# A change to a kernel

A Trainium2 kernel in raw Bass. Each change is traced through the code before it is run; then its result is given, and at the end why.

## The inputs

From the reference program:

~~~python
kernel_name = 'mk_decoder_preln_d1_seqx_r8_bbc4b0'
~~~

The reference program's inputs, by name, type and shape:

~~~text
x: float32 [4, 256, 256]
ctx_2048: float32 [4, 256, 256]
L0_attn_Wq: float32 [256, 2048]
L0_attn_Wk: float32 [256, 2048]
L0_attn_Wv: float32 [256, 2048]
L0_attn_Wo: float32 [2048, 256]
L0_attn_bo: float32 [256]
L0_ffn_gate_weight: float32 [64, 256]
L0_ffn_Wg: float32 [64, 176, 256]
L0_ffn_Wu: float32 [64, 176, 256]
L0_ffn_Wd: float32 [64, 256, 176]
L0_ffn_Sg: float32 [352, 256]
L0_ffn_Su: float32 [352, 256]
L0_ffn_Sd: float32 [256, 352]
~~~

## The kernel

This version passes the check below. Parts that the changes do not touch are left out, as marked.

~~~python
from contextlib import ExitStack
import concourse.bass as bass
from concourse import mybir
ALU = mybir.AluOpType
ACT = mybir.ActivationFunctionType
AX = mybir.AxisListType
F32 = mybir.dt.float32
F32R = mybir.dt.float32r
BF16 = mybir.dt.bfloat16
I32 = mybir.dt.int32
U32 = mybir.dt.uint32
P = 128
QUAD = 32
# ... lines 14 to 17 left out
B, S, D = 4, 256, 256
T = B * S
TILES = T // P
KT = D // P
INNER = 2048
HEAD = 64
GROUP = 512
GROUPS = INNER // GROUP
PAIRS = GROUP // P
TB = S // P
XH = 8
XD = D // XH
XSCALE = 1.0 / float(XD) ** 0.5
# ... lines 31 to 33 left out
TOPK = 6
# ... lines 35 to 41 left out
PRING = 4
# ... lines 43 to 45 left out
class Chain:
    def __init__(self, eng, sem):
        self.eng, self.sem, self.n, self.off = eng, sem, 0, None
    def link(self, ins):
        ins.then_inc(self.sem, 1)
        self.n += 1
        self.eng.wait_ge(self.sem, self.n if self.off is None else self.off + self.n)
    def enter(self, i, first, per):
        self.off, self.per = (i - first) * per, per
# ... lines 55 to 57 left out
def at_least(eng, sem, value):
    if not isinstance(value, int) or value > 0:
        eng.wait_ge(sem, value)
def one(t, i):
    if isinstance(i, int):
        return t[:, i, :]
    return t[:, bass.ds(i, 1), :].rearrange("p a n -> p (a n)")
def col(t, i):
    return t[:, i:i + 1] if isinstance(i, int) else t[:, bass.ds(i, 1)]
def decoder_layer(nc, x_in, ctx_in, wq_in, wk_in, wv_in, wo_in, bo_in, gate_in, wgu_in, wd_in, sgu_in, sd_in, out):
    ctx = ExitStack()
    with ctx:
        def sb(name, shape, dt=F32):
            return ctx.enter_context(nc.sbuf_tensor(name, shape, dt))
        def sem(name):
            return ctx.enter_context(nc.semaphore(name))
        ctx_rows = ctx_in.rearrange("b d n -> (b d) n")
        h_rows = nc.dram_tensor("h_rows", (T, D), F32, kind="Internal").ap()
        q_rows = nc.dram_tensor("q_rows", (T, D), F32, kind="Internal").ap()
        y_rows = nc.dram_tensor("y_rows", (Y_ROWS + E, D), F32, kind="Internal").ap()
        ps = ctx.enter_context(nc.psum_tensor("ps", [P, 8, BANK], F32))
        ident = sb("ident", [P, P])
# ... lines 80 to 88 left out
        eps_t = sb("eps_t", [P, 1])
        bo_row = sb("bo_row", [1, D])
        x_s = sb("x_s", [P, TILES, D])
        xn_s = sb("xn_s", [P, TILES, D])
        stats = sb("stats", [P, TILES, 6])
# ... lines 94 to 100 stand in the diff
        wgu_s = sb("wgu_s", [P, RING, KT * 2 * M])
        wd_s = sb("wd_s", [MHP, RING, 2 * D])
        slot_of = sb("slot_of", [P, TILES, PAD_E], BF16)
        vals = sb("vals", [P, TILES, PAD_E, VALS], BF16)
        vals_now = sb("vals_now", [P, 2, TILES, CAP], BF16)
# ... lines 106 to 111 left out
        PART = KT * GROUP
# ... lines 113 to 115 left out
        xT_hi = sa("xT_hi", [P, KT, T], F32R)
        xT_lo = sa("xT_lo", [P, KT, T], F32R)
# ... lines 118 to 126 left out
        cross_memory = ExitStack()
        ctx.enter_context(cross_memory)
        def sc_(name, shape, dt=F32):
            return cross_memory.enter_context(nc.sbuf_tensor(name, shape, dt))
        q_raw = sc_("q_raw", [3 * XD, 2, XH // 2, D])
# ... lines 132 to 138 stand in the diff
        mx = sc_("mx", [P, PRING, 2])
        nmx = sc_("nmx", [P, PRING, 2])
        psm = sc_("psm", [P, PRING, 2])
        prs = sc_("prs", [P, PRING, 2])
        cross_memory.close()
        xnT = sb("xnT", [P, KT, T])
# ... lines 145 to 159 left out
        hT_j = sb("hT_j", [P, 2, KT, P])
# ... lines 161 to 172 left out
        xeT = sb("xeT", [P, 2, KT, CAP])
        he_a = sb("he_a", [CAP, 2, M])
        heT = sb("heT", [MHP, 2, 2, CAP])
        y_t = [sb(f"y_t{i}", [P, TOPK * D]) for i in range(2)]
        ysum = sb("ysum", [P, 2, D])
        over_s = sb("over_s", [E, D])
        names = """bo_loaded ctx_loaded gate_loaded sgu_loaded sd_loaded
            consts zeros_ready y_zeroed dve_step pool_step act_step
# ... lines 181 to 187 stand in the diff
            oe_made oe_moved over_made out_ready out_stored over_loaded""".split()
        s = {n: sem(n) for n in names}
        wgu_loaded = [sem(f"wgu_loaded{i}") for i in range(RING)]
        wd_loaded = [sem(f"wd_loaded{i}") for i in range(RING)]
        gathered = [sem(f"gathered{i}") for i in range(RING)]
# ... lines 193 to 198 stand in the diff
        block = ctx.enter_context(nc.Block())
        TURNS = E // RING
        XT = 4
        PJ = [0, 1]
        KV = 2
        HO = 4
        AT = 6
        AO = 7
        SB = [0, 1, 2, 3]
# ... lines 208 to 213 stand in the diff
        NPROJ = len(PROJ)
        NQ = 2 * PAIRS
        WQ, WK, WV, WO = range(4)
        def w_split(g, part):
            return g * 4 + part + 1
# ... lines 219 to 226 left out
        def _(sp):
            for j in range(TILES):
                sp.dma_start(x_s[:, j, :], x_in[j * P:(j + 1) * P, :]).then_inc(x_loaded[j], 16)
            sp.dma_start(bo_row[:, :], bo_in).then_inc(s["bo_loaded"], 16)
            def load_group(g):
                cols = slice(g * GROUP, (g + 1) * GROUP) if isinstance(g, int) else bass.ds(g * GROUP, GROUP)
                for part, src in enumerate((wq_in, wk_in, wv_in)):
                    at_least(sp, s["w_lo_ready"], w_split(g - 1, part))
                    sp.dma_start(w_raw[:, part, :].rearrange("p (k n) -> p k n", k=KT),
                                 src[:, cols].rearrange("(k p) n -> p k n", p=P)).then_inc(w_loaded[part], 16)
                at_least(sp, s["w_lo_ready"], w_split(g - 1, WO))
# ... lines 238 to 245 stand in the diff
            sp.wait_ge(s["pads_ready"], 1)
            sp.dma_start(sd_s[0:MH, :, :], sd_in).then_inc(s["sd_loaded"], 16)
            sp.wait_ge(s["zeros_ready"], 1)
            for j in range(TILES):
                for i in range(2):
                    rows = P * TOPK // 2
                    sp.dma_start(y_rows[(2 * j + i) * rows:(2 * j + i + 1) * rows, :].rearrange("(p k) n -> p (k n)", p=P),
                                 zeros[:, :]).then_inc(s["y_zeroed"], 16)
            def load_expert(e, turn, i, before):
                if before:
                    sp.wait_ge(s["gu_made"], e - RING + 1)
                sp.dma_start(wgu_s[:, i, :], wgu_in[e] if isinstance(e, int) else
                             wgu_in[bass.ds(e, 1)].rearrange("a p n -> (a p) n")).then_inc(wgu_loaded[i], 16)
                if before:
                    sp.wait_ge(s["oe_made"], e - RING + 1)
                sp.dma_start(wd_s[0:MH, i, :], wd_in[e] if isinstance(e, int) else
                             wd_in[bass.ds(e, 1)].rearrange("a p n -> (a p) n")).then_inc(wd_loaded[i], 16)
            for i in range(RING):
                load_expert(i, 0, i, False)
            with sp.Fori(2, GROUPS) as g:
                load_group(g)
            def load_heads(raw, src, b, half, loaded):
                rows = slice(b * S, (b + 1) * S) if isinstance(b, int) else bass.ds(b * S, S)
                heads = src[rows, :].rearrange("(c h p) n -> p c h n", c=2, p=XD)
                for part in range(3):
                    sp.dma_start(raw[part * XD:(part + 1) * XD, half, :, :], heads[:, half, :, :]).then_inc(loaded[half], 16)
# ... lines 272 to 290 stand in the diff
            with sp.Fori(1, TURNS) as r:
                for i in range(RING):
                    load_expert(r * RING + i, r, i, True)
            for i in range(RING):
                sp.wait_ge(scattered[i], 16 * TURNS)
            sp.dma_start(over_s[:, :], y_rows[Y_ROWS:Y_ROWS + E, :]).then_inc(s["over_loaded"], 16)
            for j in range(TILES):
                if j >= 2:
                    sp.wait_ge(s["out_ready"], j - 1)
                sp.dma_start(y_t[j % 2][:, :], y_rows[j * P * TOPK:(j + 1) * P * TOPK, :].rearrange(
                    "(p k) n -> p (k n)", k=TOPK)).then_inc(y_loaded[j % 2], 16)
                if j >= 1:
                    sp.wait_ge(s["out_ready"], j)
                    sp.dma_start(out[(j - 1) * P:j * P, :], x_s[:, j - 1, :]).then_inc(s["out_stored"], 16)
            sp.wait_ge(s["out_ready"], TILES)
            sp.dma_start(out[(TILES - 1) * P:T, :], x_s[:, TILES - 1, :]).then_inc(s["out_stored"], 16)
            sp.wait_ge(s["out_stored"], 16 * TILES)
        @block.gpsimd
        def _(pool):
            chain = Chain(pool, s["pool_step"])
            link = chain.link
            link(pool.memset(ident[:, :], 0.0))
            pool.affine_select(out=ident[:, :], in_=ident[:, :], compare_op=ALU.not_equal, fill=1.0, base=0,
# ... lines 314 to 318 left out
            def split(g, part):
                pool.wait_ge(s["w_hi_ready"], w_split(g, part))
                pool.tensor_tensor(w_lo[:, part, :], w_raw[:, part, :], w_hi[:, part, :].bitcast(F32),
                                   ALU.subtract).then_inc(s["w_lo_ready"], 1)
# ... lines 323 to 350 left out
                      allow_small_or_imprecise_dtypes=True).then_inc(s["consts"], 1)
            pool.iota(vals[:, :, 0:E, 1], pattern=[[P, TILES], [0, E]], base=0, channel_multiplier=0,
                      allow_small_or_imprecise_dtypes=True).then_inc(s["consts"], 1)
            pool.memset(slot_of[:, :, :], -1.0).then_inc(s["consts"], 1)
# ... lines 355 to 373 stand in the diff
                    pool.wait_ge(s["xT_moved"], TILES)
                    src = (xnT[:, :, (j0 + i) * P:(j0 + i + 1) * P] if isinstance(j0, int)
                           else xnT[:, :, bass.ds((j0 + i) * P, P)])
                    pool.tensor_copy(hT_j[:, i, :, :], src).then_inc(s["hT_staged"], 1)
            stage_tokens(0)
            with pool.Fori(1, TILES // 2) as half:
                stage_tokens(half * 2)
            bound = pool.alloc_register()
            def gather(e, turn, i):
# ... lines 383 to 386 left out
                pool.indirect_dma_start(xe[:, i, :], None, h_rows, bass.IndirectOffsetOnAxis(ap=src_now[:, i:i + 1], axis=0),
                                        bounds_check=bound, oob_is_err=False).then_inc(gathered[i], 16)
            def scatter(e, i):
# ... lines 390 to 392 left out
                pool.indirect_dma_start(y_rows, bass.IndirectOffsetOnAxis(ap=dst_now[:, i:i + 1], axis=0), oe[:, i, :], None,
# ... lines 394 to 396 left out
            def turn(r, last=False):
                for i in range(RING):
                    scatter(r * RING + i, i)
                    if not last:
                        gather(r * RING + i + RING, r + 1, i)
            turn(0)
            with pool.Fori(1, TURNS - 1) as r:
# ... lines 404 to 406 left out
        def _(act):
            def root(n):
                act.wait_ge(s["var_ready"], n)
                nc.scalar.activation(std[:, :], mv[:, :, 1], ACT.Sqrt, bias=eps_t[:, 0:1]).then_inc(s["std_ready"], 1)
            def move_transposed(rows, first, to):
                for c in rows:
                    act.wait_ge(s["xT_made"], first + c + 1)
                    nc.scalar.copy(to[:, :, 2 * c * P:(2 * c + 2) * P].rearrange("p k (i n) -> p k i n", i=2),
                                   ps[:, XT + c, :].rearrange("p (i k n) -> p k i n", i=2, k=KT)).then_inc(s["xT_moved"], 1)
            def split(g, part):
                act.wait_ge(w_loaded[part], g * 16 + 16)
                part_free(act, g, part)
                nc.scalar.copy(w_hi[:, part, :], w_raw[:, part, :]).then_inc(s["w_hi_ready"], 1)
# ... lines 420 to 423 left out
            def high_heads(N, t):
                act.wait_ge(s["aT_made"], N * TB + t + 1)
                at_least(act, s["attn_made"], (N - 1) * TB + t + 1)
                nc.scalar.copy(aT_hi[:, :, t * P:(t + 1) * P],
                               ps[:, AT, :].rearrange("p (a n) -> p a n", a=PAIRS)).then_inc(s["aT_hi_ready"], 1)
            def move_projection(g, n):
# ... lines 430 to 440 left out
                else:
                    ins = nc.scalar.copy(v_s[:, t, :, 0:HEAD], src.rearrange("p (a n) -> p a n", a=2 * PAIRS))
                ins.then_inc(s["proj_moved"], 1)
            def attend(g, first=False, last=False):
                for n in range(NPROJ):
                    move_projection(g, n)
                    if first and n == 1:
                        move_transposed(range(TILES // 4, TILES // 2), 0, xT_hi)
                    if n in (2, 3) and not first:
# ... lines 450 to 455 left out
                    if n == NQ + 4 * TB - 1 and not last:
                        split(g + 1, WQ)
            attend(0, first=True)
            with act.Fori(1, GROUPS - 1) as g:
                attend(g)
            attend(GROUPS - 1, last=True)
            for t in range(TB):
                high_heads(GROUPS * B - 1, t)
            root(2)
            def high_parts(b, half):
                n = b * 2 + half
                for loaded, st, raw, ready in ((k_loaded, k_st, k_raw, "k_hi_ready"), (q_loaded, q_st, q_raw, "q_hi_ready")):
# ... lines 468 to 501 stand in the diff
            nc.scalar.activation(sc[:, :, :], lg[:, :, :], ACT.Exp).then_inc(s["lg_exped"], 1)
            def shared(j0):
                for i in range(2):
                    act.wait_ge(s["sh_gu_made"], j0 + i + 1)
# ... lines 506 to 509 left out
                    nc.scalar.copy(sh_T[:, i, :, :], ps[0:MHP, 2, :].rearrange("p (k n) -> p k n", k=MSP)).then_inc(s["shT_moved"], 1)
            shared(0)
            with act.Fori(1, TILES // 2) as half:
                shared(half * 2)
            act.wait_ge(s["overT_made"], 1)
            nc.scalar.copy(w_overT[:, :], ps[0:E, 6:8, :].rearrange("p a n -> p (a n)")).then_inc(s["overT_moved"], 1)
# ... lines 516 to 519 left out
            def move_heT(e, i):
                act.wait_ge(s["heT_made"], e + 1)
                at_least(act, s["oe_made"], e - 1)
                nc.scalar.copy(heT[:, i % 2, :, :], ps[0:MHP, 3, 0:2 * CAP].rearrange("p (k n) -> p k n", k=2)).then_inc(s["heT_moved"], 1)
            def move_oe(e, turn, i):
                act.wait_ge(s["oe_made"], e + 1)
                if not isinstance(turn, int) or turn > 0:
                    act.wait_ge(scattered[i], turn * 16)
                nc.scalar.copy(dst_now[:, i:i + 1], col(dst_f, e))
# ... lines 529 to 532 left out
            def turn(r, last=False):
                for i in range(RING):
                    e = r * RING + i
                    if not last or i < RING - 2:
                        silu(e + 2, i)
                    if not last or i < RING - 1:
# ... lines 539 to 541 left out
            with act.Fori(1, TURNS - 1) as r:
# ... lines 543 to 545 left out
        def _(dve):
# ... lines 547 to 550 left out
            def layer_stats(n):
# ... lines 552 to 561 left out
                link(nc.vector.reciprocal(rstd[:, :], std[:, :]))
                for j in range(TILES):
                    nc.vector.tensor_scalar(xn_s[:, j, :], x_s[:, j, :], mv[:, j, 0:1], rstd[:, j:j + 1],
                                            ALU.subtract, ALU.mult).then_inc(s["xn_ready"], 1)
            layer_stats(1)
            for c in range(TILES // 2):
                dve.wait_ge(s["xT_moved"], c + 1)
                cols = slice(2 * c * P, (2 * c + 2) * P)
                nc.vector.tensor_tensor(xT_lo[:, :, cols].rearrange("p k (i n) -> p k i n", i=2),
                                        ps[:, XT + c, :].rearrange("p (i k n) -> p k i n", i=2, k=KT),
                                        xT_hi[:, :, cols].bitcast(F32).rearrange("p k (i n) -> p k i n", i=2),
                                        ALU.subtract).then_inc(s["xT_lo_ready"], 1)
            dve.wait_ge(s["bo_spread"], 1)
            dve.wait_ge(s["xn_ready"], TILES)
# ... lines 576 to 579 left out
            def lay_kv(N):
# ... lines 581 to 583 left out
                for h in range(2):
                    r = slice(h * HEAD, (h + 1) * HEAD)
                    ins = nc.vector.tensor_copy(kv_s[r, :, h, :], kv[r, :, h * (HEAD + 1):(h + 1) * (HEAD + 1)])
                ins.then_inc(s["kv_laid"], 1)
            def norm_heads(N, t):
# ... lines 589 to 593 left out
                nc.vector.reciprocal(inverse, ho[:, :, :, HEAD:HEAD + 1]).then_inc(s["rn_ready"], 1)
                dve.wait_ge(s["rn_ready"], n + 1)
                at_least(dve, s["aT_made"], n - TB + 1)
                for c in range(2):
                    ins = nc.vector.scalar_tensor_tensor(out=a_s[:, t, c * PAIRS:(c + 1) * PAIRS, :],
                                                         in0=inverse[:, c].broadcast_to([P, PAIRS, HEAD]), scalar=1.0 / FLOOR,
                                                         in1=ho[:, c, :, 0:HEAD], op0=ALU.min, op1=ALU.mult)
                ins.then_inc(s["heads_normed"], 1)
            def low_heads(N, t):
                dve.wait_ge(s["aT_hi_ready"], N * TB + t + 1)
                cols = slice(t * P, (t + 1) * P)
                nc.vector.tensor_tensor(aT_lo[:, :, cols], ps[:, AT, :].rearrange("p (a n) -> p a n", a=PAIRS),
                                        aT_hi[:, :, cols].bitcast(F32), ALU.subtract).then_inc(s["aT_lo_ready"], 1)
            def add_attention(N, b):
                dve.wait_ge(s["attn_made"], (N + 1) * TB)
                xs = x_s[:, 2 * b:2 * b + 2, :].rearrange("p a n -> p (a n)")
                at_least(dve, s["attn_added"], N)
                nc.vector.tensor_tensor(xs, xs, ps[:, AO, :], ALU.add).then_inc(s["attn_added"], 1)
# ... lines 612 to 619 left out
            def attend(g, first=False):
                if not first:
# ... lines 622 to 625 left out
            attend(0, first=True)
            with dve.Fori(1, GROUPS) as g:
                attend(g)
            finish(GROUPS * B - 1, B - 1, False)
            dve.wait_ge(s["attn_added"], GROUPS * B)
            layer_stats(2)
            def add_cross(b, half):
# ... lines 633 to 677 stand in the diff
            wide = [P, TILES, E]
            def spread(t):
                return t.rearrange("p (j a) -> p j a", a=1).broadcast_to(wide)
            link(nc.vector.tensor_reduce(tmx[:, :], lp, AX.X, ALU.max))
            nc.vector.tensor_tensor(lg[:, :, :], lp, spread(tmx[:, :]), ALU.subtract).then_inc(s["lg_ready"], 1)
            dve.wait_ge(s["lg_exped"], 1)
            link(nc.vector.tensor_reduce(tmx[:, :], sc[:, :, :], AX.X, ALU.add))
            link(nc.vector.reciprocal(tmx[:, :], tmx[:, :]))
            link(nc.vector.tensor_tensor(sc[:, :, :], sc[:, :, :], spread(tmx[:, :]), ALU.mult))
            link(nc.vector.tensor_reduce(flat(gsc), flat(sc).rearrange("p (c n) -> p c n", n=E // NG), AX.X, ALU.max))
# ... lines 688 to 701 left out
            link(nc.vector.tensor_tensor(flat(tmp).rearrange("p (c n) -> p c n", n=E // NG),
                                         flat(sc).rearrange("p (c n) -> p c n", n=E // NG),
                                         flat(gm).rearrange("p (c a) -> p c a", a=1).broadcast_to([P, TILES * NG, E // NG]),
                                         ALU.mult))
# ... lines 706 to 713 left out
            for n in range(TOPK):
# ... lines 715 to 719 left out
                link(nc.vector.scalar_tensor_tensor(out=rank1[:, :, :], in0=oh[:, :, :], scalar=float(n + 1),
                                                    in1=rank1[:, :, :], op0=ALU.mult, op1=ALU.add))
            nc.vector.tensor_scalar(mask_b[:, :, :], rank1[:, :, :], 0.0, None, ALU.is_gt).then_inc(s["mask_ready"], 1)
            link(nc.vector.tensor_scalar(mask[:, :, :], rank1[:, :, :], 0.0, None, ALU.is_gt))
            link(nc.vector.tensor_tensor(w_te[:, :, :], tmp[:, :, :], mask[:, :, :], ALU.mult))
            nc.vector.tensor_copy(vals[:, :, 0:E, 2], rank1[:, :, :])
            link(nc.vector.tensor_copy(vals[:, :, 0:E, 3], w_te[:, :, :]))
            link(nc.vector.tensor_tensor(ra[:, :, :], w_te[:, :, :], vals[:, :, 0:E, 3], ALU.subtract))
            link(nc.vector.tensor_copy(vals[:, :, 0:E, 4], ra[:, :, :]))
            link(nc.vector.tensor_tensor(ra[:, :, :], ra[:, :, :], vals[:, :, 0:E, 4], ALU.subtract))
# ... lines 730 to 737 left out
            link(nc.vector.tensor_tensor(rb[:, :, :], rb[:, :, :], mask[:, :, :], ALU.mult))
# ... lines 739 to 741 left out
            nc.vector.scalar_tensor_tensor(out=w_over[:, :, :], in0=pos[:, :, :], scalar=float(CAP - 1),
                                           in1=w_te[:, :, :], op0=ALU.is_ge, op1=ALU.mult).then_inc(s["over_ready"], 1)
# ... lines 744 to 751 left out
            def tables(e, i):
# ... lines 753 to 762 left out
                nc.vector.scalar_tensor_tensor(out=dst_f[:, two], in0=row_of[:, :], scalar=slot_is_own[:, 0:1],
                                               in1=dst_base[:, two], op0=ALU.mult, op1=ALU.add).then_inc(s["tab_moved"], 1)
            def move_xeT(e, i, wait_used=False):
# ... lines 766 to 768 left out
                nc.vector.tensor_copy(xeT[:, i % 2, :, :].rearrange("p k n -> p (k n)"),
                                      ps[:, 2, 0:KT * CAP]).then_inc(s["xeT_moved"], 1)
            def mult(e, i):
                dve.wait_ge(s["silu_done"], e + 1)
                at_least(dve, s["heT_made"], e - 1)
                nc.vector.tensor_tensor(he[:, i % 2, :, 0:MH], he_a[:, i % 2, :].rearrange("p (k n) -> p k n", k=2),
                                        ps[0:CAP, i % 2, M:2 * M].rearrange("p (k n) -> p k n", k=2),
                                        ALU.mult).then_inc(s["he_ready"], 1)
            def shared(j0):
                for i in range(2):
                    dve.wait_ge(s["sh_silu"], j0 + i + 1)
                    at_least(dve, s["shT_made"], j0 + i - 1)
                    nc.vector.tensor_tensor(sh_h[:, i, :, 0:MH], sh_s[:, i, :].rearrange("p (k n) -> p k n", k=MSP),
                                            ps[:, 1, 0:MS].rearrange("p (k n) -> p k n", k=MSP), ALU.mult).then_inc(s["sh_mult"], 1)
# ... lines 783 to 829 left out
        def _(pe):
            def transpose_rows(rows, ready):
                for c in rows:
                    pe.wait_ge(s["xn_ready"], ready + 2 * c + 2)
# ... lines 834 to 886 left out
            def transpose_heads(N, t):
                pe.wait_ge(s["heads_normed"], N * TB + t + 1)
                at_least(pe, s["aT_lo_ready"], N * TB + t)
                for p in range(PAIRS):
                    ins = pe.transpose(ps[:, AT, p * P:(p + 1) * P], a_s[:, t, 2 * p:2 * p + 2, :].rearrange("p a n -> p (a n)"),
                                       ident[:, :])
                ins.then_inc(s["aT_made"], 1)
            def attention_out(g, N, b, t):
                pe.wait_ge(s["aT_lo_ready"], N * TB + t + 1)
                if t == 0:
                    at_least(pe, s["attn_added"], N)
                    if b == 0:
                        pe.wait_ge(s["w_lo_ready"], w_split(g, WO))
                exact(ps[:, AO, t * D:(t + 1) * D],
                      [(parts(aT_hi, aT_lo, ALL, p, slice(t * P, (t + 1) * P)),
                        parts(w_hi, w_lo, ALL, WO, slice(p * D, (p + 1) * D))) for p in range(PAIRS)]).then_inc(s["attn_made"], 1)
            def attend(g, first=False):
                N, b = g * B - 1, B - 1
                for n in range(NQ):
                    if first and n == 2:
                        transpose_rows(range(TILES // 4, TILES // 2), 0)
                    if first and n == PAIRS:
                        pe.wait_ge(s["xT_lo_ready"], TILES // 2)
                    project(g, n)
                    if not first:
# ... lines 912 to 919 left out
                if first:
# ... lines 921 to 934 left out
            attend(0, first=True)
            with pe.Fori(1, GROUPS) as g:
                attend(g)
            for t in range(TB):
                heads(GROUPS * B - 1, B - 1, t)
            for t in range(TB):
                transpose_heads(GROUPS * B - 1, t)
            for t in range(TB):
# ... lines 943 to 991 stand in the diff
            pe.wait_ge(s["gate_loaded"], 16)
            for j in range(TILES):
                for k in range(KT):
                    ins = pe.matmul(ps[:, 4, j * E:(j + 1) * E], xnT[:, k, j * P:(j + 1) * P], gate_s[:, k, :],
                                    start=(k == 0), stop=(k == KT - 1))
# ... lines 997 to 1007 left out
            for j in range(TILES):
                ins = pe.transpose(ps[0:E, 6 + j // 4, (j % 4) * P:(j % 4 + 1) * P], w_over[:, j, :], ident[:, :])
# ... lines 1010 to 1012 left out
            def shared(j0):
                for i in range(2):
                    pe.wait_ge(s["hT_staged"], j0 + i + 1)
                    at_least(pe, s["sh_mult"], j0 + i)
                    for half in range(2):
                        for k in range(KT):
                            ins = pe.matmul(ps[:, half, 0:MS], hT_j[:, i, k, :], sgu_s[:, k, half * MS:(half + 1) * MS],
                                            start=(k == 0), stop=(k == KT - 1))
# ... lines 1021 to 1023 left out
                    for k in range(MSP):
                        ins = pe.transpose(ps[0:MHP, 2, k * P:(k + 1) * P], sh_h[:, i, k, :], ident[:, :])
# ... lines 1026 to 1032 left out
            with pe.Fori(1, TILES // 2) as half:
                shared(half * 2)
# ... lines 1035 to 1044 left out
            def transpose_tokens(e, turn, i, first=False):
                pe.wait_ge(gathered[i % RING], turn * 16 + 16)
                if first:
                    at_least(pe, s["xeT_moved"], e)
                for k in range(KT):
                    ins = pe.transpose(ps[:, 2, k * CAP:(k + 1) * CAP], xe[:, i % RING, k * P:(k + 1) * P], ident[0:CAP, 0:CAP])
                    if k == KT - 1:
# ... lines 1052 to 1139 left out
~~~

## The check

Each version is built for the chip and then run in the instruction-level simulator with its race detector on. The run must end, and the outputs must be finite and agree with the reference within bounds. A version can fail by a data race, a semaphore race, a deadlock, NaN or inf, wrong values, a read of memory that it has not written, or a refusal by the build. The simulator fills memory that was never written with NaN and refuses most reads of bytes that still belong to an earlier tile. The race detector takes semaphore waits and drains, with what follows from them, as order. Queue order serves between TensorE's matmuls and transposes, except in the row-tile case below; on another engine it does not order a compute instruction's write after an earlier compute instruction's read, whatever the distance. It also counts as data races, when nothing orders them, two engines on one PSUM bank and 32-partition quadrant, reads included; two matmuls from different row tiles of one tiling mode into one bank and quadrant; and two Pool instructions in which different Q7 cores both read or both write the same 16 partitions, the cores being counted from each operand's start partition. A wait on an engine's compute instruction covers its earlier compute instructions. Most reads of SBUF or PSUM bytes last written under another tensor's name are refused, padding included.

## Change 1, to the kernel above

~~~diff
--- before.py
+++ after.py
@@ -94,7 +94,7 @@
         mv = sb("mv", [P, TILES, 2])
         std = sb("std", [P, TILES])
         rstd = sb("rstd", [P, TILES])
-        ctx_s = sb("ctx_s", [P, B, KT * D])
+        ctx_b = sb("ctx_b", [P, KT, D])
         gate_s = sb("gate_s", [P, KT, E])
         sgu_s = sb("sgu_s", [P, KT, 2 * MS])
         sd_s = sb("sd_s", [MHP, MSP, D])
@@ -132,7 +132,6 @@
         k_raw = sc_("k_raw", [3 * XD, 2, XH // 2, D])
         q_st = sc_("q_st", [3 * XD, 2, XH // 2, D], F32R)
         k_st = sc_("k_st", [3 * XD, 2, XH // 2, D], F32R)
-        ctx_b = sc_("ctx_b", [P, KT, D])
         vT_s = sc_("vT_s", [P, KT, D])
         p_s = sc_("p_s", [P, PRING, 2, D])
         pT_s = sc_("pT_s", [P, 2, 2, D])
@@ -181,7 +180,7 @@
             var_ready std_ready xn_ready xT_made xT_moved bo_spread bo_added
             w_hi_ready w_lo_ready xT_lo_ready projected proj_moved kv_made kv_laid heads_made heads_normed
             aT_made aT_hi_ready aT_lo_ready attn_made attn_added rn_ready pads_ready
-            ctx_staged q_stored k_hi_ready q_hi_ready k_lo_ready q_lo_ready vT_made vT_moved s_made max_ready exp_done rcp_done p_normed t_made pT_moved av_made av_added
+            k_hi_ready q_hi_ready k_lo_ready q_lo_ready vT_made vT_moved s_made max_ready exp_done rcp_done p_normed t_made pT_moved av_made av_added
             h_stored logits_made lg_ready lg_exped mask_ready pos_made over_ready overT_made overT_moved
             hT_staged sh_gu_made sh_silu sh_mult shT_made shT_moved sh_made sh_added
             vals_ready oh_ready tab_made tab_moved xeT_made xeT_moved gu_made silu_done he_ready heT_made heT_moved
@@ -193,6 +192,7 @@
         scattered = [sem(f"scattered{i}") for i in range(RING)]
         y_loaded = [sem(f"y_loaded{i}") for i in range(2)]
         w_loaded = [sem(f"w_loaded{n}") for n in "qkvo"]
+        q_stored = [sem(f"q_stored{b}") for b in range(B)]
         q_loaded = [sem(f"q_loaded{i}") for i in range(2)]
         k_loaded = [sem(f"k_loaded{i}") for i in range(2)]
         x_loaded = [sem(f"x_loaded{j}") for j in range(TILES)]
@@ -208,6 +208,7 @@
         TB_ = 4
         AV = [5, 6]
         VT = 7
+        LAG = 3
         TAB = [6, 7]
         PROJ = [("q", h, p) for h in range(2) for p in range(PAIRS)]
         PROJ += [(what, b, t) for b in range(B) for what in "kv" for t in range(TB)]
@@ -238,8 +239,11 @@
                 sp.dma_start(w_raw[:, WO, :].rearrange("p (k n) -> p k n", k=PAIRS),
                              wo_in[cols, :].rearrange("(k p) n -> p k n", p=P)).then_inc(w_loaded[WO], 16)
             load_group(0)
-            sp.dma_start(ctx_s[:, :, :].rearrange("p b (k n) -> p b k n", k=KT),
-                         ctx_in.rearrange("b (k p) n -> p b k n", p=P)).then_inc(s["ctx_loaded"], 16)
+            def load_context(b):
+                at_least(sp, s["vT_made"], b)
+                rows = ctx_in[b] if isinstance(b, int) else ctx_in[bass.ds(b, 1)].rearrange("a d n -> (a d) n")
+                sp.dma_start(ctx_b[:, :, :], rows.rearrange("(k p) n -> p k n", p=P)).then_inc(s["ctx_loaded"], 16)
+            load_context(0)
             sp.dma_start(gate_s[:, :, :], gate_in).then_inc(s["gate_loaded"], 16)
             sp.dma_start(sgu_s[:, :, :], sgu_in).then_inc(s["sgu_loaded"], 16)
             load_group(1)
@@ -272,19 +276,24 @@
             sp.wait_ge(s["attn_added"], GROUPS * B)
             for half in range(2):
                 load_heads(k_raw, ctx_rows, 0, half, k_loaded)
-            sp.wait_ge(s["xn_ready"], 2 * TILES)
             for b in range(B):
+                sp.wait_ge(s["xn_ready"], TILES + 2 * b + 2)
                 sp.dma_start(q_rows[b * S:(b + 1) * S, :].rearrange("(a p) n -> p a n", p=P),
-                             xn_s[:, 2 * b:2 * b + 2, :]).then_inc(s["q_stored"], 16)
-            sp.wait_ge(s["q_stored"], 16 * B)
-            for half in range(2):
-                load_heads(q_raw, q_rows, 0, half, q_loaded)
+                             xn_s[:, 2 * b:2 * b + 2, :]).then_inc(q_stored[b], 16)
+                if b == 0:
+                    sp.wait_ge(q_stored[0], 16)
+                    for half in range(2):
+                        load_heads(q_raw, q_rows, 0, half, q_loaded)
+            for b in range(1, B):
+                sp.wait_ge(q_stored[b], 16)
             with sp.Fori(1, B) as b:
                 for half in range(2):
                     sp.wait_ge(s["k_lo_ready"], b * 2 + half - 1)
                     load_heads(k_raw, ctx_rows, b, half, k_loaded)
                     sp.wait_ge(s["q_lo_ready"], b * 2 + half - 1)
                     load_heads(q_raw, q_rows, b, half, q_loaded)
+                    if half == 0:
+                        load_context(b)
             sp.wait_ge(s["xn_ready"], 3 * TILES)
             for j in range(TILES):
                 sp.dma_start(h_rows[j * P:(j + 1) * P, :], xn_s[:, j, :]).then_inc(s["h_stored"], 16)
@@ -355,19 +364,25 @@
             with pool.Fori(1, GROUPS) as g:
                 for part in range(4):
                     split(g, part)
-            def cross(b):
-                at_least(pool, s["vT_made"], b)
-                pool.wait_ge(s["ctx_loaded"], 16)
-                pool.wait_ge(s["attn_added"], GROUPS * B)
-                pool.tensor_copy(ctx_b[:, :, :].rearrange("p k n -> p (k n)"), one(ctx_s, b)).then_inc(s["ctx_staged"], 1)
+            def low_keys(b, half):
+                pool.wait_ge(s["k_hi_ready"], b * 2 + half + 1)
+                pool.tensor_tensor(k_st[0:XD, half, :, :], k_raw[0:XD, half, :, :],
+                                   k_st[0:XD, half, :, :].bitcast(F32), ALU.subtract).then_inc(s["k_lo_ready"], 1)
+            def cross(b, last=False):
                 for h in range(XH):
                     pool.wait_ge(s["rcp_done"], b * XH + h + 1)
                     i = h % PRING
                     inverse = prs[:, i, :].rearrange("p (m a) -> p m a", a=1).broadcast_to([P, 2, D])
                     pool.tensor_tensor(p_s[:, i, :, :], p_s[:, i, :, :], inverse, ALU.mult).then_inc(s["p_normed"], 1)
+                    if h == 0:
+                        low_keys(b, 1)
+                    if h == XH // 2 and not last:
+                        low_keys(b + 1, 0)
+            low_keys(0, 0)
             cross(0)
-            with pool.Fori(1, B) as b:
+            with pool.Fori(1, B - 1) as b:
                 cross(b)
+            cross(B - 1, last=True)
             def stage_tokens(j0):
                 for i in range(2):
                     at_least(pool, s["sh_gu_made"], j0 + i - 1)
@@ -468,34 +483,39 @@
                     act.wait_ge(loaded[half], b * 48 + 48)
                     at_least(act, s["s_made"], (b - 1) * XH + (half + 1) * XH // 2)
                     nc.scalar.copy(st[:, half, :, :], raw[:, half, :, :]).then_inc(s[ready], 1)
-            def cross(b, last=False):
-                act.wait_ge(s["vT_made"], b + 1)
-                at_least(act, s["av_made"], b * XH)
-                nc.scalar.copy(vT_s[:, :, :], ps[:, VT, :].rearrange("p (k n) -> p k n", k=KT)).then_inc(s["vT_moved"], 1)
-                for h in range(XH + 2):
-                    if h < XH:
-                        act.wait_ge(s["max_ready"], b * XH + h + 1)
-                        at_least(act, s["t_made"], b * XH + h - PRING + 1)
-                        for m in range(2):
-                            ins = nc.scalar.activation(p_s[:, h % PRING, m, :], ps[:, SB[h % 4], m * D:(m + 1) * D], ACT.Exp,
-                                                       bias=nmx[:, h % PRING, m:m + 1], scale=XSCALE,
-                                                       accum_out=psm[:, h % PRING, m:m + 1])
-                        ins.then_inc(s["exp_done"], 1)
-                    if h >= 2:
-                        act.wait_ge(s["t_made"], b * XH + h - 1)
-                        at_least(act, s["av_made"], b * XH + h - 3)
-                        nc.scalar.copy(pT_s[:, h % 2, :, :].rearrange("p a n -> p (a n)"),
-                                       ps[:, TB_, :]).then_inc(s["pT_moved"], 1)
+            def move_pT(n, h):
+                act.wait_ge(s["t_made"], n + 1)
+                at_least(act, s["av_made"], n - 1)
+                nc.scalar.copy(pT_s[:, h % 2, :, :].rearrange("p a n -> p (a n)"), ps[:, TB_, :]).then_inc(s["pT_moved"], 1)
+            def cross(b, first=False, last=False):
+                for h in range(XH):
+                    n = b * XH + h
+                    act.wait_ge(s["max_ready"], n + 1)
+                    at_least(act, s["t_made"], n - PRING + 1)
+                    for m in range(2):
+                        ins = nc.scalar.activation(p_s[:, h % PRING, m, :], ps[:, SB[h % 4], m * D:(m + 1) * D], ACT.Exp,
+                                                   bias=nmx[:, h % PRING, m:m + 1], scale=XSCALE,
+                                                   accum_out=psm[:, h % PRING, m:m + 1])
+                    ins.then_inc(s["exp_done"], 1)
+                    if (h - LAG) % 2 == 0 and (h >= LAG or not first):
+                        move_pT(n - LAG, h - LAG)
                     if h == 0:
                         high_parts(b, 1)
                     if h == XH // 2 and not last:
                         high_parts(b + 1, 0)
+                    if h == LAG:
+                        act.wait_ge(s["vT_made"], b + 1)
+                        at_least(act, s["av_made"], b * XH)
+                        nc.scalar.copy(vT_s[:, :, :], ps[:, VT, :].rearrange("p (k n) -> p k n", k=KT)).then_inc(s["vT_moved"], 1)
             act.wait_ge(s["attn_added"], GROUPS * B)
             high_parts(0, 0)
-            cross(0)
+            cross(0, first=True)
             with act.Fori(1, B - 1) as b:
                 cross(b)
             cross(B - 1, last=True)
+            for h in range(XH - LAG, XH):
+                if h % 2 == 0:
+                    move_pT((B - 1) * XH + h, h)
             root(3)
             move_transposed(range(TILES // 2), TILES // 2, xnT)
             act.wait_ge(s["lg_ready"], 1)
@@ -633,45 +653,57 @@
                 dve.wait_ge(s["av_made"], b * XH + 4 * half + 4)
                 xs = one(x_s, b * 2 + half)
                 nc.vector.tensor_tensor(xs, xs, ps[:, AV[half], 0:D], ALU.add).then_inc(s["av_added"], 1)
-            def low_parts(b, half):
-                for st, raw, place, hi, lo in ((k_st, k_raw, 1, "k_hi_ready", "k_lo_ready"),
-                                               (q_st, q_raw, 2, "q_hi_ready", "q_lo_ready")):
-                    dve.wait_ge(s[hi], b * 2 + half + 1)
-                    r = slice(place * XD, (place + 1) * XD)
-                    nc.vector.tensor_tensor(st[r, half, :, :], raw[r, half, :, :], st[r, half, :, :].bitcast(F32),
-                                            ALU.subtract).then_inc(s[lo], 1)
-            def cross(b, last=False):
-                for h in range(XH + 1):
-                    if h < XH:
-                        dve.wait_ge(s["s_made"], b * XH + h + 1)
-                        at_least(dve, s["max_ready"], b * XH + h - PRING + 1)
-                        link(nc.vector.tensor_reduce(mx[:, h % PRING, :], ps[:, SB[h % 4], :].rearrange(
-                            "p (a n) -> p a n", a=2), AX.X, ALU.max))
-                        at_least(dve, s["exp_done"], b * XH + h - PRING + 1)
-                        nc.vector.tensor_scalar(nmx[:, h % PRING, :], mx[:, h % PRING, :], -XSCALE, None,
-                                                ALU.mult).then_inc(s["max_ready"], 1)
-                    if h >= 1:
-                        i = (h - 1) % PRING
-                        dve.wait_ge(s["exp_done"], b * XH + h)
-                        at_least(dve, s["p_normed"], b * XH + h - PRING)
-                        nc.vector.reciprocal(prs[:, i, :], psm[:, i, :]).then_inc(s["rcp_done"], 1)
+            def low_queries(b, half):
+                dve.wait_ge(s["q_hi_ready"], b * 2 + half + 1)
+                r = slice(2 * XD, 3 * XD)
+                nc.vector.tensor_tensor(q_st[r, half, :, :], q_raw[r, half, :, :], q_st[r, half, :, :].bitcast(F32),
+                                        ALU.subtract).then_inc(s["q_lo_ready"], 1)
+            def invert_sums(n, h):
+                dve.wait_ge(s["exp_done"], n + 1)
+                at_least(dve, s["p_normed"], n - PRING + 1)
+                nc.vector.reciprocal(prs[:, h % PRING, :], psm[:, h % PRING, :]).then_inc(s["rcp_done"], 1)
+            def move_pT(n, h):
+                dve.wait_ge(s["t_made"], n + 1)
+                at_least(dve, s["av_made"], n - 1)
+                nc.vector.tensor_copy(pT_s[:, h % 2, :, :].rearrange("p a n -> p (a n)"), ps[:, TB_, :]).then_inc(s["pT_moved"], 1)
+            def cross(b, first=False, last=False):
+                for h in range(XH):
+                    n = b * XH + h
+                    dve.wait_ge(s["s_made"], n + 1)
+                    at_least(dve, s["max_ready"], n - PRING + 1)
+                    link(nc.vector.tensor_reduce(mx[:, h % PRING, :], ps[:, SB[h % 4], :].rearrange(
+                        "p (a n) -> p a n", a=2), AX.X, ALU.max))
+                    at_least(dve, s["exp_done"], n - PRING + 1)
+                    nc.vector.tensor_scalar(nmx[:, h % PRING, :], mx[:, h % PRING, :], -XSCALE, None,
+                                            ALU.mult).then_inc(s["max_ready"], 1)
+                    if h >= 1 or not first:
+                        invert_sums(n - 1, h - 1)
+                    if (h - LAG) % 2 == 1 and (h >= LAG or not first):
+                        move_pT(n - LAG, h - LAG)
                     if h == 1:
-                        low_parts(b, 1)
+                        low_queries(b, 1)
                     if h == XH // 2 + 1 and not last:
-                        low_parts(b + 1, 0)
+                        low_queries(b + 1, 0)
+                    if h == LAG + 1 and not first:
+                        add_cross(b - 1, 1)
                     if h == XH - 1:
                         add_cross(b, 0)
-                add_cross(b, 1)
             before = chain.n
-            low_parts(0, 0)
-            cross(0)
+            low_queries(0, 0)
+            cross(0, first=True)
             with dve.Fori(1, B - 1) as b:
                 chain.enter(b, 1, chain.n - before)
                 cross(b)
             chain.leave(B - 2)
             cross(B - 1, last=True)
+            invert_sums(B * XH - 1, XH - 1)
+            for h in range(XH - LAG, XH):
+                if h % 2 == 1:
+                    move_pT((B - 1) * XH + h, h)
+            add_cross(B - 1, 1)
             dve.wait_ge(s["av_added"], 2 * B)
-            dve.wait_ge(s["q_stored"], 16 * B)
+            for b in range(B):
+                dve.wait_ge(q_stored[b], 16)
             layer_stats(3)
             dve.wait_ge(s["logits_made"], 1)
             lp = ps[:, 4, :].rearrange("p (j e) -> p j e", j=TILES)
@@ -943,49 +975,59 @@
                 attention_out(GROUPS - 1, GROUPS * B - 1, B - 1, t)
             pe.wait_ge(s["attn_added"], GROUPS * B)
             pe.wait_ge(s["proj_moved"], GROUPS * NPROJ)
-            def cross(b):
-                pe.wait_ge(s["ctx_staged"], b + 1)
+            def values(b):
+                pe.wait_ge(s["ctx_loaded"], b * 16 + 16)
                 at_least(pe, s["vT_moved"], b)
                 for n in range(2):
-                    for t in range(KT):
-                        q = n * KT + t
-                        ins = pe.transpose(ps[:, VT, q * P:(q + 1) * P], ctx_b[:, t, n * P:(n + 1) * P], ident[:, :])
+                    for k in range(KT):
+                        q = n * KT + k
+                        ins = pe.transpose(ps[:, VT, q * P:(q + 1) * P], ctx_b[:, k, n * P:(n + 1) * P], ident[:, :])
                 ins.then_inc(s["vT_made"], 1)
-                for h in range(XH + 3):
-                    if h < XH:
-                        half, j = h // 4, h % 4
-                        if j == 0:
-                            pe.wait_ge(s["k_lo_ready"], b * 2 + half + 1)
-                            pe.wait_ge(s["q_lo_ready"], b * 2 + half + 1)
-                        at_least(pe, s["exp_done"], b * XH + h - 3)
-                        for m in range(2):
-                            ins = pe.matmul(ps[:, SB[h % 4], m * D:(m + 1) * D], q_st[:, half, j, m * P:(m + 1) * P],
-                                            k_st[:, half, j, :], start=True, stop=True)
-                        ins.then_inc(s["s_made"], 1)
-                    if 2 <= h <= XH + 1:
-                        pe.wait_ge(s["p_normed"], b * XH + h - 1)
-                        at_least(pe, s["pT_moved"], b * XH + h - 2)
-                        for n in range(2):
-                            for m in range(2):
-                                q = n * 2 + m
-                                ins = pe.transpose(ps[:, TB_, q * P:(q + 1) * P], p_s[:, (h - 2) % PRING, m, n * P:(n + 1) * P],
-                                                   ident[:, :])
-                        ins.then_inc(s["t_made"], 1)
-                    if h >= 3:
-                        a = h - 3
-                        pe.wait_ge(s["pT_moved"], b * XH + a + 1)
-                        if a == 0:
-                            pe.wait_ge(s["vT_moved"], b + 1)
-                        if a % 4 == 0:
-                            at_least(pe, s["av_added"], b * 2 + a // 4 - 1)
-                        r = slice(a % 4 * QUAD, a % 4 * QUAD + QUAD)
-                        for n in range(2):
-                            ins = pe.matmul(ps[r, AV[a // 4], 0:D], vT_s[:, n, a * XD:(a + 1) * XD], pT_s[:, a % 2, n, :],
-                                            start=(n == 0), stop=(n == 1))
-                        ins.then_inc(s["av_made"], 1)
-            cross(0)
+            def scores(b, n, h):
+                half, j = h // 4, h % 4
+                if j == 0:
+                    pe.wait_ge(s["k_lo_ready"], b * 2 + half + 1)
+                    pe.wait_ge(s["q_lo_ready"], b * 2 + half + 1)
+                at_least(pe, s["exp_done"], n - 3)
+                for m in range(2):
+                    ins = pe.matmul(ps[:, SB[j], m * D:(m + 1) * D], q_st[:, half, j, m * P:(m + 1) * P],
+                                    k_st[:, half, j, :], start=True, stop=True)
+                ins.then_inc(s["s_made"], 1)
+            def transpose_probs(n, h):
+                pe.wait_ge(s["p_normed"], n + 1)
+                at_least(pe, s["pT_moved"], n)
+                for k in range(2):
+                    for m in range(2):
+                        q = k * 2 + m
+                        ins = pe.transpose(ps[:, TB_, q * P:(q + 1) * P], p_s[:, h % PRING, m, k * P:(k + 1) * P], ident[:, :])
+                ins.then_inc(s["t_made"], 1)
+            def weigh_values(b, n, h):
+                pe.wait_ge(s["pT_moved"], n + 1)
+                if h == 0:
+                    pe.wait_ge(s["vT_moved"], b + 1)
+                if h % 4 == 0:
+                    at_least(pe, s["av_added"], b * 2 + h // 4 - 1)
+                r = slice(h % 4 * QUAD, h % 4 * QUAD + QUAD)
+                for k in range(2):
+                    ins = pe.matmul(ps[r, AV[h // 4], 0:D], vT_s[:, k, h * XD:(h + 1) * XD], pT_s[:, h % 2, k, :],
+                                    start=(k == 0), stop=(k == 1))
+                ins.then_inc(s["av_made"], 1)
+            def cross(b, first=False):
+                values(b)
+                for h in range(XH):
+                    n = b * XH + h
+                    scores(b, n, h)
+                    if h >= LAG or not first:
+                        transpose_probs(n - LAG, (h - LAG) % XH)
+                    if h >= LAG + 1 or not first:
+                        weigh_values(b if h >= LAG + 1 else b - 1, n - LAG - 1, (h - LAG - 1) % XH)
+            cross(0, first=True)
             with pe.Fori(1, B) as b:
                 cross(b)
+            for h in range(XH - LAG, XH + 1):
+                if h < XH:
+                    transpose_probs((B - 1) * XH + h, h)
+                weigh_values(B - 1, (B - 1) * XH + h - 1, h - 1)
             pe.wait_ge(s["av_added"], 2 * B)
             transpose_rows(range(TILES // 2), 2 * TILES)
             pe.wait_ge(s["xT_moved"], TILES)
~~~

### Trace

1. Hunks in order.
 - `ctx_s` (8 KiB per partition) becomes a permanent `ctx_b` (2 KiB), and the `cross_memory` copy goes.
 - `ctx_staged` and the single `q_stored` leave the names; a list `q_stored[b]` and `LAG = 3` arrive.
 - SP: `load_context(b)` per batch; q rows stored per batch, with batch 0's heads loaded early.
 - Pool: the staging copy goes; `low_keys` arrives at partitions 0..31.
 - ACT: `move_pT` for even heads; the `vT_s` copy moves to `h == LAG`.
 - DVE: `low_queries`, `invert_sums`, `move_pT` for odd heads; `add_cross(b-1, 1)` moves into the next batch; the `q_stored` waits are split.
 - PE: `values`, `scores`, `transpose_probs` and `weigh_values`, pipelined across batches; banks 0-3, 4, 5-6, 7.

2. `ctx_b`: is it overwritten while read, or read unwritten? The DMA for b waits `vT_made >= b`, and the count b is put on the last transpose of `values(b-1)`. PE waits `ctx_loaded >= b*16+16`: 16, 32, 48, 64. Load b cannot start until PE has passed its wait for 16b, so no partial count mixes. Shape: `ctx_in[b]` is [256, 256], viewed as p, k=2, n=256, which fits [P, KT, D]. Space shrinks.

3. q staging: does the early load outrun its data? `layer_stats(2)` raises `xn_ready` from 8 by one per tile. Store b waits 8+2b+2: 10 for tiles 0,1 and 16 for tiles 6,7. `q_stored[0] >= 16` precedes the load of rows 0..255; the later stores touch other rows. All other `q_stored[b]` are waited before the Fori.
 The removed wait for 16 also ordered DVE's writes to `x_s` after the reads in `layer_stats(2)`. `add_cross(0, *)` writes tiles 0,1 and descends from `xn_ready >= 10`, which covers their reads. Batches 1..3 descend from loads issued after `q_stored[3]`, hence from 16. For `layer_stats(3)`, DVE waits all four semaphores. Every removed order has a replacement.

4. Split parts: does k with low at place 0 still pair? q is (hi, hi, lo), k is now (lo, hi, hi): qh·kl + qh·kh + ql·kh, the same three products. All Pool operands start at partition 0, so cores 0 and 1 keep partitions 0..31, as in the full-width `p_s` multiply; no two cores meet on one group. SBUF operands suit Pool, which the Trainium skill bars only from PSUM. `low_keys` waits `k_hi_ready`, and ACT's `high_parts` before it waited for the load and `s_made`. Order of increments: (0,0), then (b,1) after head 0 and (b+1,0) after head 4; the last call omits (4,0). Counts 2b+half+1 match PE's and SP's waits.

5. `pT_moved` is now raised by two engines: can the increments swap? ACT handles h=1,3,5,7, that is heads 6 (prior), 0, 2, 4. DVE handles h=0,2,4,6, that is heads 5, 7 (prior), 1, 3. Tails: ACT 6, DVE 5 and 7. Each head is moved once. Move n waits `t_made >= n+1`; that transpose waited `pT_moved >= n`. So increment n+1 always follows increment n, across engines, and the two reads of bank 4 are apart for the same reason. Slot reuse: `av_made >= n-1` means head n-2 was weighed, and -3, -2, -1 mod 2 give 1, 0, 1. The shared semaphore is serial.

6. Rings. Exp n overwrites `p_s` slot n%4 after `t_made >= n-3`, which descends from `p_normed` and `rcp_done` of head n-4, covering `psm` too. `prs` waits `p_normed >= n-3` in `invert_sums`; `nmx` waits `exp_done >= n-3`; `mx` waits `max_ready >= n-3`. Score bank n%4 waits `exp_done >= n-3`. All four slots are guarded.

7. Bank 7 and `vT_s`. `values(b)` waits `vT_moved >= b`. ACT's copy at h=3 waits `vT_made >= b+1` and `av_made >= 8b`. PE weighs prior head 7 in its trip h=3 (n-4 = 8b-1), before it needs `vT_moved >= b+1` at h=4. Prior head 7 was moved by DVE at h=2. No cycle, and the old values are used up first.

8. Banks 5 and 6. `weigh_values` at PE h=0 is prior head 4 with waits `(b-1)*2+1-1`: for b=1 this is 0, for b=3 it is 4, meaning `add_cross(1,1)` is done. At h=4, head 0 waits 2b-1, meaning `add_cross(b-1,0)` from DVE's h=7. DVE order is (0,0),(0,1),(1,0)..., counts 1..8. Its (b-1,1) at h=4 waits `av_made >= 8b`, reached at PE h=3. The quadrants still to be read are not overwritten.

9. Could the steady pipeline deadlock? At PE trip n: scores need exp n-4; transpose n-3 needs normalisation of that head, fed by DVE's trip n-2, and the move of n-4 from trip n-1 on ACT or DVE. That move needs transpose n-4 (PE trip n-1) and weigh n-6 (PE trip n-2). Seen from PE trip n, all of these lie in earlier trips. Pool's `low_keys(b+1,0)` after head 4 needs ACT's `high_parts` at its h=4, needing SP loads behind `k_lo_ready >= 2b+1` and `q_lo_ready >= 2b+1`, already made. SP's `load_context(b+1)` needs `vT_made >= b+1`, made at the start of PE's batch b. For half 1, SP needs 2b+2, made by Pool after head 0 and DVE at h=1. It flows.

10. End. PE h=5..8 transposes 5, 6, 7 and weighs 4..7. Head 5's transpose needs head 4 moved by ACT at h=7. Head 7's needs ACT's tail move of 6, which precedes `root(3)`. DVE's tail inverts head 7, moves 5 then 7, then adds at `av_made >= 32`. PE's `av_added >= 8` closes it.

11. Chain: `cross` holds eight `link` calls in each form, and the new helpers have none, so `per` is 8 throughout. The bodies of `chain.leave` and of some buffers reusing the cross memory are left out. Their users follow `av_added >= 8`, where Pool's and DVE's last cross reads are already covered through `p_normed` and `pT_moved`.

12. Weighing: no fault was followed to a failure. The riskiest new access is the pair of engines raising `pT_moved` and reading bank 4; `at_least(pe, s["pT_moved"], n)` before each transpose closes it. The forecast is a pass, with remaining doubt on left-out lines.

Verdict before the run: it passes the check (chance of passing: 84 in 100).

### Result

The version passed the check.

## Why change 1 passed

A near version failed with a data race:

~~~text
RaceCondition: Serialization hazard (Pool instruction with Q7 core 2 reading SBUF partitions 32-47 then Pool instruction with Q7 core 0 reading SBUF partitions 32-47): the earlier instruction is Pool instruction #49 and engine Pool is only synchronized with Pool instructions through #48 when the current instruction issues; two Q7 cores both reading, or both writing, the same 16 SBUF partitions at the same time can corrupt data and hang the Pool engine (seen on trn2 hardware). Make the Pool engine wait for the earlier instruction's completion before it issues the current one.
Earlier instruction:
[cut]
~~~

From that version to this one:

~~~diff
--- before.py
+++ after.py
@@ -367,6 +367,6 @@
             def low_keys(b, half):
                 pool.wait_ge(s["k_hi_ready"], b * 2 + half + 1)
-                pool.tensor_tensor(k_st[XD:2 * XD, half, :, :], k_raw[XD:2 * XD, half, :, :],
-                                   k_st[XD:2 * XD, half, :, :].bitcast(F32), ALU.subtract).then_inc(s["k_lo_ready"], 1)
+                pool.tensor_tensor(k_st[0:XD, half, :, :], k_raw[0:XD, half, :, :],
+                                   k_st[0:XD, half, :, :].bitcast(F32), ALU.subtract).then_inc(s["k_lo_ready"], 1)
             def cross(b, last=False):
                 for h in range(XH):
~~~

The riskiest spot is Pool's new `low_keys`, interleaved with the `p_s` multiplies and with no completion wait between Pool instructions. It holds because of `pool.tensor_tensor(k_st[0:XD, half, :, :], k_raw[0:XD, half, :, :], ...`. XD is 256 / 8 = 32, and the operands start at partition 0, so core 0 takes 0-15 and core 1 takes 16-31. The multiply on `p_s[:, i, :, :]` also starts at 0 and gives each core the same groups, so no two cores share one.

The near version used `k_st[XD:2 * XD, ...]`. Counted from start 32, core 0 reads 32-47, which core 2 reads in a full-width instruction. The message names exactly this: core 2, then core 0, on 32-47, with Pool synchronized only through #48 while the earlier is #49. The pair is likely the `p_s` multiply followed by `low_keys`; the message as cut shows neither operand. The rule comes from the check and the message, which reports the hazard as seen on trn2 hardware.

The move to place 0 keeps the arithmetic: q is (hi, hi, lo) and k is (lo, hi, hi), the same three products. In the kernel before the change, DVE did this subtraction at place 1, so Pool's cores were not involved.

The trace in hindsight. Step 4 decided it: "All Pool operands start at partition 0" and "no two cores meet on one group" are what separates this version from the near one. The recount agrees: `pT_moved` by ACT for heads 6, 0, 2, 4 and by DVE for 5, 7, 1, 3; `av_added >= 4` for b=3 in step 8; `av_made >= 32` and `av_added >= 8` at the end. Step 11 rested on left-out lines, the body of `chain.leave` and the later users of the cross memory. The pass settles those doubts for the simulator. Step 12 named the shared `pT_moved` as riskiest; the near version shows the Pool start partition was at least as exposed.

To carry over. When elementwise work on a partition slice moves to Pool beside full-width Pool instructions, count the Q7 cores from each operand's start partition and check that no two different cores both read, or both write, the same 16-partition group, or that a completion wait or an explicit drain stands between.
